# A change to a kernel

A Trainium2 kernel in raw Bass. Each change is traced through the code before it is run; then its result is given, and at the end why.

## The inputs

From the reference program:

~~~python
kernel_name = 'mk_decoder_postln_d1_seqx_r2_098e56'
~~~

The reference program's inputs, by name, type and shape:

~~~text
x: float32 [4, 1024, 512]
ctx_1024: float32 [4, 1024, 512]
mask_BxSxS2_ik1: int32 [4, 1024, 1024]
L0_attn_Wa: float32 [512, 16]
L0_attn_ba: float32 [16]
L0_attn_We: float32 [512, 16]
L0_attn_be: float32 [16]
L0_attn_Wi: float32 [512, 512]
L0_attn_Wo: float32 [512, 512]
L0_attn_Wv: float32 [512, 512]
L0_attn_Wout: float32 [512, 512]
L0_attn_chi: float32 [16]
L0_attn_beta_p: float32 [16]
L0_attn_iv_p: float32 [16]
L0_attn_ov_p: float32 [16]
L0_xattn_Wq: float32 [512, 512]
L0_xattn_bq: float32 [512]
L0_xattn_Wk: float32 [512, 512]
L0_xattn_bk: float32 [512]
L0_xattn_Wv: float32 [512, 512]
L0_xattn_bv: float32 [512]
L0_xattn_Wo: float32 [512, 512]
L0_xattn_bo: float32 [512]
L0_ffn_sim_matrix: float32 [512, 16]
L0_ffn_gates: float32 [16]
L0_ffn_q_proj: float32 [16, 512, 64]
L0_ffn_k_proj: float32 [16, 512, 64]
L0_ffn_v_proj: float32 [16, 512, 64]
L0_ffn_o_proj: float32 [16, 64, 512]
~~~

## The kernel

This version passes the check below. Parts that the changes do not touch are left out, as marked.

~~~python
import math
from contextlib import ExitStack
import concourse.bass as bass
from concourse import mybir
P = 128
B, S, D, H = 4, 1024, 512, 16
DH = D // H
KT = D // P
TT = S // P
CH = 512
NC_ = S // CH
PAIRS = H // 2
VW = DH + 2
EPS = 1e-5
# ... lines 15 to 20 stand in the diff
ACT = mybir.ActivationFunctionType
AX = mybir.AxisListType
F32 = mybir.dt.float32
# ... lines 24 to 27 left out
def attention_steps(masked):
    smax = lambda p: [("smax", p, h, t, c) for h in range(2) for t in range(TT) for c in range(NC_)]
    steps = [("Q", g, c) for g in range(KT) for c in range(NC_)]
    steps += [("K", 0, c) for c in range(NC_)]
    rest = [] if masked else [("EX",)] + [("AP", c) for c in range(NC_)]
# ... lines 33 to 81 stand in the diff
    ctx = ExitStack()
    with ctx:
        used = [0]
# ... lines 85 to 89 left out
        def sb(name, shape, dt=F32, at=None):
            n = wide[dt]
            for k in shape[1:]:
                n *= k
            if at is None:
                at = start + used[0]
                used[0] += -(-n // 64) * 64
                assert used[0] + 64 <= size, (name, used[0], size)
            t = nc.alloc_sbuf_tensor_at(f"{name}_{int(masked)}", shape, dt, offset=at)
            place[name] = at
            return t
        place = {}
        sem = lambda n: ctx.enter_context(nc.semaphore(f"{n}_{int(masked)}"))
        stack = sb("stack", [P, SLOTS, 4, S], F32R)
        x_hi = stack[:, 1, :, :]
        x_lo = stack[:, 2, :, :]
# ... lines 106 to 108 left out
        qk = sb("qk", [P, 4, S], F32R)
        v_ext = sb("v_ext", [P, TT, H, VW])
        w0 = sb("w0", [P, 2, KT, D], F32R)
        probs = sb("probs", [P, PRING, S])
# ... lines 113 to 122 stand in the diff
        stats = sb("stats", [P, 6])
        mv = sb("mv", [P, TT, 2])
        sd = sb("sd", [P, TT])
        rstd = sb("rstd", [P, TT])
        tmp = sb("tmp", [P, TT])
        xts = sb("xts", [P, 2, KT, P], at=place["u"])
        if masked:
            mask_q = sb("mask_q", [P, TT, S], BF16)
            mask_k = sb("mask_k", [P, TT, S], FP8)
            mstage = sb("mstage", [P, 2, CH], I32)
            eye8 = sb("eye8", [P, P], FP8)
# ... lines 134 to 142 left out
        else:
            apx = sb("apx", [P, NC_, CH])
# ... lines 145 to 154 left out
        psum = lambda n, shape: ctx.enter_context(nc.psum_tensor(f"{n}_{int(masked)}", shape, F32))
        work = [psum(f"work{b}", [P, CH]) for b in range(2)]
        scores = [psum(f"scores{b}", [P, S]) for b in range(2)]
        acc = psum("acc", [P, NC_, CH])
        const_in = sem("const_in")
        turn_sem = sem("turn_sem")
        setup = sem("setup")
        apart = sem("apart")
        work_full = [sem(f"work_full{b}") for b in range(2)]
        work_free = [sem(f"work_free{b}") for b in range(2)]
        stage_full = [sem(f"stage_full{b}") for b in range(2)]
        stage_free = sem("stage_free")
        chunk_ready = sem("chunk_ready")
        proj_done = sem("proj_done")
        group_split = sem("group_split")
        ones_set = sem("ones_set")
        stacked = [sem(f"stacked{s}") for s in range(SLOTS)]
        mrow_ready = sem("mrow_ready")
        mrow_in = [sem(f"mrow_in{s}") for s in range(SLOTS)]
        st_full = sem("st_full")
# ... lines 175 to 180 stand in the diff
        res_ready = sem("res_ready")
        ct_split = sem("ct_split")
        out_done = sem("out_done")
# ... lines 184 to 190 left out
        if masked:
# ... lines 192 to 194 left out
            maskk_ready = sem("maskk_ready")
# ... lines 196 to 198 left out
        else:
            gate_sum = sem("gate_sum")
            gate_exp = sem("gate_exp")
# ... lines 202 to 208 stand in the diff
        chunks += [("wv", 0), ("wv", 1), ("wo", 0), ("wo", 1)]
        NCH = len(chunks)
        chunk_no = {c: n for n, c in enumerate(chunks)}
        upto = lambda what: max(n for n, c in enumerate(chunks) if c[0] == what) + 1
        projections = ("wq", "wk", "wv", "wo")
# ... lines 214 to 220 stand in the diff
            n = use_no[step]
            eng.wait_ge(work_full[n % 2], i * PER + n // 2 + 1)
            return work[n % 2], work_free[n % 2]
        def alone(eng):
            eng.sem_inc(apart, 1)
        block = ctx.enter_context(nc.Block(f"layer{int(masked)}"))
        @block.sync
        def _(sp):
            consts = [(eye, io["eye"]), (neg_eye, io["neg_eye"]), (sel_den, io["sel_den"])]
# ... lines 230 to 238 left out
            else:
                sp.dma_start(sel_ap[:, :, :], io["sel_ap"]).then_inc(const_in, 16)
                sp.dma_start(wsm_raw[:, :, 0:H], io["wa"].rearrange("(k p) h -> p k h", p=P)).then_inc(const_in, 16)
                sp.dma_start(wsm_raw[:, :, H:2 * H], io["we"].rearrange("(k p) h -> p k h", p=P)).then_inc(const_in, 16)
                sp.dma_start(bsm[:, 0:H], io["ba"].partition_broadcast(P)).then_inc(const_in, 16)
                sp.dma_start(bsm[:, H:2 * H], io["be"].partition_broadcast(P)).then_inc(const_in, 16)
# ... lines 245 to 257 left out
            sp.wait_ge(setup, 3)
            with sp.Fori(0, B) as i:
                def load_chunk(n):
                    what, k = chunks[n]
                    sp.wait_ge(stage_free, 1 + i * NCH + max(n - 1, 0))
# ... lines 263 to 281 left out
                def stack_pair(p):
                    s = p % SLOTS
                    sp.wait_ge(group_split, i * KT + p // 2 + 1)
                    alone(sp)
                    if p >= SLOTS:
                        sp.wait_ge(st_full, 1 + i * H * TT + 2 * TT * (p - SLOTS + 1))
                    elif p > 0:
                        sp.wait_ge(proj_done, 1 + i * 4 + 3)
# ... lines 290 to 301 stand in the diff
                    sp.dma_start(stack[3 * DH:3 * DH + 1, p % SLOTS, 0:2, :].bitcast(F32),
                                 mrow[:, :].bitcast(F32)).then_inc(mrow_in[p % SLOTS], 16)
                for n in range(chunk_no[("wk", 0)]):
                    load_chunk(n)
                if masked:
# ... lines 307 to 322 stand in the diff
                        stack_pair(p + 2)
                    if p + 1 < PAIRS and p > 0:
                        max_row(p + 1)
                    if p == 5:
                        sp.wait_ge(group_split, i * KT + KT)
                        alone(sp)
# ... lines 329 to 331 left out
        def _(pool):
# ... lines 333 to 345 left out
            pool.drain().then_inc(setup, 1)
            with pool.Fori(0, B) as i:
                def split_chunk(n):
                    what, k = chunks[n]
                    hi, lo = chunk_parts(what, k)
                    if what == "x" and k == 0:
                        pool.wait_ge(st_full, 1 + i * H * TT)
# ... lines 353 to 365 stand in the diff
                    split(stage[:, n % 2, :], hi, lo).then_inc(stage_free, 1)
                    pool.drain()
                    pool.engine_nop().then_inc(chunk_ready, 1)
                def split_group(g):
# ... lines 370 to 376 stand in the diff
                            pool.wait_ge(work_free[n % 2], 1 + i * PER + n // 2 + 1)
                    if g == 1:
                        for c in range(NC_):
                            n = use_no[("K", KT - 1, c)]
                            pool.wait_ge(work_free[n % 2], 1 + i * PER + n // 2 + 1)
                    if g == 0:
                        pool.wait_ge(out_done, 1 + i * TT)
                    alone(pool)
                    split(q_raw[:, g, :], qk[:, 0, :], qk[:, 1, :])
# ... lines 386 to 394 left out
                pool.wait_ge(proj_done, 1 + i * 4 + 3)
# ... lines 396 to 399 left out
                pool.engine_nop().then_inc(ones_set, 1)
# ... lines 401 to 409 left out
                        pool.tensor_tensor(y[:, t, :], y[:, t, :], bo[:, :], ALU.add)
                        pool.drain()
                    pool.engine_nop().then_inc(bo_added, 1)
# ... lines 413 to 421 stand in the diff
                    part = lambda k: qk[:, t % 4, k * D:(k + 1) * D].rearrange("p (g n) -> p g n", g=KT)
                    split(q_raw[:, :, t * P:(t + 1) * P], part(0), part(1)).then_inc(ct_split, 1)
                    pool.drain()
        @block.tensor
        def _(pe):
            pe.wait_ge(setup, 3)
            pe.wait_ge(const_in, 16 * (7 if masked else 27))
            with pe.Fori(0, B) as i:
                def parts(out, hi_l, lo_l, hi_r, lo_r):
                    for k in range(KT):
                        for n, (a, b) in enumerate(((hi_l, hi_r), (hi_l, lo_r), (lo_l, hi_r))):
                            last = pe.matmul(out, a(k), b(k), start=(k == 0 and n == 0),
                                             stop=(k == KT - 1 and n == 2))
# ... lines 435 to 491 stand in the diff
                                     lambda k: x_hi[:, k, c * CH:(c + 1) * CH],
                                     lambda k: x_lo[:, k, c * CH:(c + 1) * CH])
                    elif kind == "V":
                        t = step[1]
                        if t == 0:
# ... lines 497 to 503 stand in the diff
                                         lambda k: x_lo[:, k, t * P:(t + 1) * P],
                                         lambda k: wsm[:, 0, k, :], lambda k: wsm[:, 1, k, :])
                    elif kind == "AP":
                        pe.wait_ge(gate_ready, i + 1)
                        for t in range(TT // NC_):
                            last = pe.matmul(bank[0:H, t * P:(t + 1) * P],
                                             gate[:, step[1] * (TT // NC_) + t, 0:H], eye[:, :],
                                             start=True, stop=True)
                    elif kind == "smax":
                        _, p, h, t, c = step
                        if h == 0 and t == 0 and c == 0:
                            smax_ready(p)
                        s = p % SLOTS
                        last = pe.matmul(bank[:, :], stack[0:3 * DH, s, h, t * P:(t + 1) * P],
                                         stack[0:3 * DH, s, 2 + h, c * CH:(c + 1) * CH], start=True, stop=True)
                    elif kind == "mneg":
                        pe.wait_ge(mm_ready, i * PAIRS + step[1] + 1)
                        last = pe.matmul(bank[0:2 * TT, 0:P], mm[:, :], neg_eye[:, :], start=True, stop=True)
                    elif kind == "apx":
                        _, p, c = step
                        pe.wait_ge(ap_ready, (i + 1) * NC_)
# ... lines 525 to 533 stand in the diff
                            for t in range(TT):
                                last = pe.matmul(bank[a:a + DH, h // 4:h // 4 + 1], v_ext[:, t, h, 0:DH],
                                                 ones[:, :], start=(t == 0), stop=(t == TT - 1))
                    elif kind == "RZ":
                        pe.wait_ge(vm_ready, i + 1)
                        pe.wait_ge(chunk_ready, i * NCH + upto("wo"))
                        last = parts(bank[:, :], lambda k: vm[:, 0, k, :], lambda k: vm[:, 1, k, :],
                                     lambda k: w0[:, 0, k, :], lambda k: w0[:, 1, k, :])
                    elif kind == "out":
                        t = step[1]
                        if t == 0:
                            pe.wait_ge(chunk_ready, i * NCH + upto("wo"))
                        pe.wait_ge(ct_split, 1 + i * TT + t + 1)
                        last = parts(bank[:, :], lambda k: qk[:, t % 4, k * P:(k + 1) * P],
                                     lambda k: qk[:, t % 4, D + k * P:D + (k + 1) * P],
                                     lambda k: w0[:, 0, k, :], lambda k: w0[:, 1, k, :])
                    elif kind == "xt":
# ... lines 551 to 553 left out
                        for k in range(KT):
                            last = pe.transpose(bank[:, k * P:(k + 1) * P], y[:, t, k * P:(k + 1) * P], eye[:, :])
                    elif kind == "pad":
                        last = pe.matmul(bank[0:2 * TT, 0:P], mm[:, :], neg_eye[:, :], start=True, stop=True)
                    last.then_inc(work_full[n % 2], 1)
                    if step in (("Q", KT - 1, NC_ - 1), ("K", KT - 1, NC_ - 1), ("V", TT - 1), ("out", TT - 1)):
                        pe.drain().then_inc(proj_done, 1)
# ... lines 561 to 563 left out
        def _(act):
# ... lines 565 to 574 left out
            with act.Fori(0, B) as i:
                for step in steps:
                    kind = step[0]
                    if kind in ("Q", "K"):
                        _, g, c = step
# ... lines 580 to 591 left out
                    elif kind == "EX":
                        act.wait_ge(gate_sum, i + 1)
                        act.activation(gate[:, :, :], gate[:, :, :], ACT.Exp, scale=-1.0).then_inc(gate_exp, 1)
                    elif kind == "AP":
                        bank, free = wait_full(act, i, step)
                        c = step[1]
                        act.activation(ap_t[0:H, c * CH:(c + 1) * CH], bank[0:H, :], ACT.Copy).then_inc(free, 1)
                        act.drain().then_inc(ap_ready, 1)
                    elif kind == "mneg":
                        bank, free = wait_full(act, i, step)
                        p = step[1]
                        if p > 0:
                            s = (p - 1) % SLOTS
                            act.wait_ge(mrow_in[s], (i * len(pair_slots[s]) + pair_slots[s].index(p - 1) + 1) * 16)
                        act.activation(mrow[:, :], bank[0:2 * TT, 0:P], ACT.Copy).then_inc(free, 1)
                        act.drain().then_inc(mrow_ready, 1)
                    elif kind == "apx":
                        bank, free = wait_full(act, i, step)
                        _, p, c = step
                        act.wait_ge(u_ready, 1 + (i * PAIRS + p) * NC_)
                        act.activation(apx[:, c, :], bank[:, :], ACT.Copy).then_inc(free, 1)
                        act.drain().then_inc(apx_ready, 1)
                    elif kind == "RZ":
                        bank, free = wait_full(act, i, step)
                        act.activation(rz[:, :], bank[:, :], ACT.Copy).then_inc(free, 1)
                        act.drain().then_inc(rz_ready, 1)
                    elif kind == "pad":
                        bank, free = wait_full(act, i, step)
# ... lines 620 to 633 stand in the diff
                            act.wait_ge(var_ready, i + 1)
                            act.activation(sd[:, :], tmp[:, :], ACT.Sqrt).then_inc(sd_ready, 1)
# ... lines 636 to 648 left out
            act.wait_ge(stored, 1 + B * 16)
            for b in range(2):
# ... lines 651 to 657 stand in the diff
                dve.memset(v_ext[:, :, :, DH:VW], 1.0)
                dve.tensor_scalar(eye8[:, :], eye[:, :], 16384.0, None, ALU.mult, saturate=False)
            else:
                dve.memset(v_ext[:, :, :, DH + 1:VW], 1.0)
# ... lines 662 to 682 left out
                for k in range(KT):
                    dve.tensor_scalar(y[:, k, :], wo_as_is[:, k, :], turn[:, 5, k:k + 1], None, ALU.mult)
                dve.drain()
                for k in range(KT):
                    dve.scalar_tensor_tensor(out=y[:, k, :], in0=wo_swapped[:, k, :], scalar=turn[:, 7, k:k + 1],
                                             in1=y[:, k, :], op0=ALU.mult, op1=ALU.add)
                dve.drain().then_inc(turn_sem, 1)
# ... lines 690 to 695 stand in the diff
                            dve.wait_ge(xt_stored[b], 1 + i * (TT // 2) * 16)
                    for c in range(NC_):
                        if masked:
                            dve.tensor_copy(u[:, c, :], acc[:, c, :]).then_inc(u_ready, 1)
                        else:
                            dve.wait_ge(apx_ready, (i * PAIRS + p) * NC_ + c + 1)
                            dve.tensor_tensor(u[:, c, :], acc[:, c, :], apx[:, c, :], ALU.mult).then_inc(u_ready, 1)
                def maxima(p):
                    if p > 0:
                        n = use_no[("mneg", p - 1)]
                        dve.wait_ge(work_full[n % 2], i * PER + n // 2 + 1)
                    alone(dve)
                    dve.drain()
                    m = mx[:, p % 2, :].rearrange("p (n c) -> p n c", c=NC_)
                    if masked:
                        dve.tensor_tensor(mm[:, :], m[:, :, 0], m[:, :, 1], ALU.max)
                        dve.drain()
                        dve.tensor_scalar(mm[:, :], mm[:, :], ABSENT, None, ALU.max).then_inc(mm_ready, 1)
                    else:
                        dve.tensor_tensor(mm[:, :], m[:, :, 0], m[:, :, 1], ALU.max).then_inc(mm_ready, 1)
                for step in steps:
                    kind = step[0]
                    if step == ("Q", 0, 0) and masked:
                        for t in range(TT):
                            for c in range(NC_):
                                n = NC_ * t + c
                                dve.wait_ge(mstage_full[n % 2], (i * NC_ * TT + n // 2 + 1) * 16)
                                dve.tensor_scalar(mask_q[:, t, c * CH:(c + 1) * CH], mstage[:, n % 2, :], 0,
                                                  MASKED, ALU.is_equal, ALU.mult).then_inc(mstage_free, 1)
                        dve.drain()
# ... lines 726 to 732 stand in the diff
                                dve.wait_ge(mstage_full[n % 2], (i * NC_ * TT + n // 2 + 1) * 16)
                                alone(dve)
                                dve.tensor_scalar(mask_k[:, t, c * CH:(c + 1) * CH], mstage[:, n % 2, :], 0,
                                                  MASKED / 16384.0, ALU.is_equal, ALU.mult, saturate=False).then_inc(mstage_free, 1)
                        dve.drain().then_inc(maskk_ready, 1)
                    if kind == "V":
                        t = step[1]
                        bank, free = wait_full(dve, i, step)
                        val = bank[:, :].rearrange("p (h d) -> p h d", h=H)
                        if masked:
                            dve.tensor_tensor(v_ext[:, t, :, 0:DH], val,
                                              bv[:, :].rearrange("p (h d) -> p h d", h=H), ALU.add).then_inc(free, 1)
                        else:
                            dve.tensor_tensor(v_ext[:, t, :, 0:DH], val,
                                              gate[:, t, H:2 * H].unsqueeze(2).to_broadcast([P, H, DH]),
                                              ALU.mult).then_inc(free, 1)
                    elif kind == "EX":
# ... lines 750 to 761 left out
                        dve.tensor_copy(v_ext[:, :, :, DH:DH + 1], gate[:, :, H:2 * H].unsqueeze(3))
                    elif kind == "smax":
                        _, p, h, t, c = step
                        bank, free = wait_full(dve, i, step)
                        j = (h * TT + t) * NC_ + c
                        if masked:
                            alone(dve)
                            dve.tensor_tensor_reduce(bank[:, :], bank[:, :], mask_q[:, t, c * CH:(c + 1) * CH],
                                                     1.0, -3e38, ALU.add, ALU.max,
# ... lines 771 to 777 stand in the diff
                        dve.tensor_scalar(vmean[:, :], bank[:, 0:KT], 1.0 / S, None, ALU.mult).then_inc(free, 1)
                        dve.drain()
                        wide_mean = vmean[:, :].unsqueeze(2).to_broadcast([P, KT, P])
                        dve.tensor_copy(vm[:, 0, :, :], wide_mean)
                        dve.drain()
# ... lines 783 to 818 stand in the diff
                        if t == 0:
                            dve.wait_ge(res_in, i * 16 + 16)
# ... lines 821 to 825 left out
                        if t == TT - 1:
# ... lines 827 to 839 left out
                            for q in range(TT):
                                dve.tensor_scalar(y[:, q, :], y[:, q, :], mv[:, q, 0:1], rstd[:, q:q + 1],
                                                  ALU.subtract, ALU.mult).then_inc(x_ready, 1)
E = 16
HD = 64
WIDE = E * HD
FK = WIDE // P
RING = 4
INV = HD ** -0.5
XC = 256
def ffn_steps():
    steps = [("LG",)] + [("proj", w, t) for w in range(6) for t in range(TT)]
# ... lines 852 to 867 left out
def expert_layer(nc, io):
    steps = ffn_steps()
    PER = len(steps) // RING
    use_no = {s: n for n, s in enumerate(steps)}
    ctx = ExitStack()
    with ctx:
# ... lines 874 to 877 left out
        def sb(name, shape, dt=F32, at=None):
            n = 4
            for k in shape[1:]:
                n *= k
            if at is None:
                at = start + used[0]
                used[0] += -(-n // 64) * 64
                assert used[0] + 64 <= size, (name, used[0], size)
            place[name] = at
            return nc.alloc_sbuf_tensor_at(f"{name}_e", shape, dt, offset=at)
        place = {}
        sem = lambda n: ctx.enter_context(nc.semaphore(f"{n}_e"))
# ... lines 890 to 898 left out
        part = sb("part", [P, HD])
# ... lines 900 to 904 left out
        eye = sb("eye", [P, P])
# ... lines 906 to 928 left out
        bank_of = [ctx.enter_context(nc.psum_tensor(f"work{b}_e", [P, CH], F32)) for b in range(RING)]
        const_in = sem("const_in")
        setup = sem("setup")
# ... lines 932 to 934 left out
        work_free = [sem(f"work_free{b}") for b in range(RING)]
# ... lines 936 to 943 left out
        proj_done = sem("proj_done")
# ... lines 945 to 968 left out
        def wait_full(eng, i, step):
            n = use_no[step]
            eng.wait_ge(work_full[n % RING], i * PER + n // RING + 1)
            return bank_of[n % RING], work_free[n % RING]
        def alone(eng):
            eng.sem_inc(apart, 1)
        block = ctx.enter_context(nc.Block("experts"))
        @block.sync
        def _(sp):
# ... lines 978 to 1010 left out
        def _(pool):
# ... lines 1012 to 1028 left out
        def _(pe):
# ... lines 1030 to 1105 left out
        def _(act):
# ... lines 1107 to 1116 left out
            with act.Fori(0, B) as i:
                for step in steps:
# ... lines 1119 to 1137 left out
                    elif kind == "score":
# ... lines 1139 to 1141 left out
                        act.activation(prob[:, qt % 2, c * CH:c * CH + keys(qt, c)], bank[:, 0:keys(qt, c)], ACT.Exp,
                                       scale=INV, bias=nmax[:, qt, 0:1], accum_out=total[:, qt, c:c + 1])\
                           .then_inc(free, 1)
                        act.drain().then_inc(prob_ready, 1)
                    elif kind == "prob_t":
                        _, qt, c = step
# ... lines 1148 to 1152 left out
                    elif kind == "mixed_t":
                        _, qt, g = step
# ... lines 1155 to 1167 left out
        def _(dve):
# ... lines 1169 to 1207 left out
            with dve.Fori(0, B) as i:
                for step in steps:
# ... lines 1210 to 1269 left out
                    elif kind == "proj":
                        _, w, t = step
                        bank, free = wait_full(dve, i, step)
                        prod = weighted[:, t % 2, :]
                        dve.tensor_tensor(prod.rearrange("p (e d) -> p e d", d=HD),
                                          bank[:, :].rearrange("p (e d) -> p e d", d=HD),
                                          rw[:, t, (w % 2) * 8:(w % 2) * 8 + 8].unsqueeze(2)
                                          .to_broadcast([P, 8, HD]), ALU.mult).then_inc(free, 1)
# ... lines 1278 to 1287 left out
                    elif kind == "score":
                        _, qt, c = step
# ... lines 1290 to 1321 left out
                    elif kind == "mixed_t":
                        _, qt, g = step
# ... lines 1324 to 1326 left out
                        dve.tensor_tensor(dst(1), bank_of[n % RING][:, :], dst(0).bitcast(F32), ALU.subtract)\
                           .then_inc(work_free[n % RING], 1)
                        dve.drain().then_inc(lo_ready, 1)
                    elif kind == "out":
# ... lines 1331 to 1337 left out
                        if t == TT - 1:
# ... lines 1339 to 1349 left out
                            dve.tensor_tensor(rstd[:, :], rstd[:, :], sd[:, :], ALU.mult)
                            dve.drain()
                            for q in range(TT):
                                dve.tensor_scalar(y[:, q, :], y[:, q, :], mv[:, q, 0:1], rstd[:, q:q + 1],
                                                  ALU.subtract, ALU.mult).then_inc(y_ready, 1)
def constants():
    import numpy as np
# ... lines 1357 to 1367 stand in the diff
    for p in range(PAIRS):
        for h in range(2):
            ap[2 * p + h, p, 64 * h:64 * h + DH + 1] = 1.0
            ap[H, p, 64 * h + DH + 1] = 1.0
    return {"eye": eye, "neg_eye": -eye, "sel_den1": sel[False], "sel_den2": sel[True], "sel_ap": ap, "sign": sign,
            "causal": np.where(np.arange(P)[None, :] > np.arange(P)[:, None], np.float32(-1e30), np.float32(0)),
            "lower": np.tril(np.ones((E, E), np.float32), -1)}
# ... lines 1375 to 1377 left out
def program(nc, ins, out):
# ... lines 1379 to 1381 left out
    attention(nc, False, dict(
        q_src=ins["x_t"], kv_src=ins["x_t"], res=ins["x"], wq=ins["L0_attn_Wi"], wk=ins["L0_attn_Wo"],
        wv=ins["L0_attn_Wv"], wo=ins["L0_attn_Wout"], wo_swapped=ins["Wout_swapped"],
# ... lines 1385 to 1387 left out
        sel_den=ins["sel_den1"], sel_ap=ins["sel_ap"], sign=ins["sign"]))
    attention(nc, True, dict(
# ... lines 1390 to 1392 left out
        sel_den=ins["sel_den2"]))
    expert_layer(nc, dict(
        src_t=x2_t, res=x2, sim=ins["L0_ffn_sim_matrix"], gates=ins["L0_ffn_gates"], wq=ins["q_proj_t"],
        wk=ins["k_proj_t"], wv=ins["v_proj_t"], wo=ins["o_proj"], out=out, eye=ins["eye"],
        causal=ins["causal"], lower=ins["lower"]))
def kernel(**inputs):
# ... lines 1399 to 1418 left out
    ins = {name: nc.dram_tensor(name, a.shape, mybir.dt.from_np(a.dtype), kind="ExternalInput").ap()
# ... lines 1420 to 1424 left out
~~~

## The check

Each version is built for the chip and then run in the instruction-level simulator with its race detector on. The run must end, and the outputs must be finite and agree with the reference within bounds. A version can fail by a data race, a semaphore race, a deadlock, NaN or inf, wrong values, a read of memory that it has not written, or a refusal by the build. The simulator fills memory that was never written with NaN and refuses most reads of bytes that still belong to an earlier tile.

## Change 1, to the kernel above

~~~diff
--- before.py
+++ after.py
@@ -15,6 +15,7 @@
 SCALE = DH ** -0.5
 MASKED = -57344.0 * 16384.0
 ABSENT = -1e8
+STACK_DMAS = 6
 SLOTS = 3
 PRING = 4
 ALU = mybir.AluOpType
@@ -33,49 +34,63 @@
     rest += [("K", g, c) for g in range(1, KT) for c in range(NC_)] + [("V", t) for t in range(TT)]
     first = smax(0)
     lead = 6
-    every = -(-len(first) // (len(rest) - lead))
+    every = -(-len(first) // (len(rest) - lead - 1))
     for n, step in enumerate(rest):
+        if n == len(rest) - 1:
+            steps += first + [("mneg", 0)]
         steps.append(step)
         if n >= lead:
             steps += first[:every]
             first = first[every:]
-    steps += first
     if masked:
         steps.append(("CS",))
-    steps.append(("mneg", 0))
+    GAPS = 4
+    ahead = [m for p in range(1, PAIRS) for m in smax(p)]
+    left = 0
+    due = []
     for p in range(PAIRS):
-        extra = [[] for _ in range(TT)]
-        if p == 0:
-            ahead = smax(1) + smax(2)
-            for kt in range(TT):
-                extra[kt] += ahead[8 * kt:8 * kt + 8]
-            extra[5].append(("mneg", 1))
-        else:
-            extra[1] += [("den", p - 1, c) for c in range(NC_)]
-            if 2 <= p + 1 < PAIRS:
-                extra[2].append(("mneg", p + 1))
-            if p + 2 < PAIRS:
-                ahead = smax(p + 2)
-                for kt in range(1, TT):
-                    extra[kt] += ahead[5 * (kt - 1):5 * kt]
-        if masked:
-            if p == 2:
-                extra[3].append(("RZ",))
-        else:
-            extra[6] += [("apx", p, c) for c in range(NC_)]
+        extra = {}
+        if p > 0:
+            extra[7] = [("den", p - 1)]
+            extra[11] = [("bc", p - 1, 0)]
+            extra[13] = [("bc", p - 1, 1)]
+        if masked and p == 2:
+            extra[15] = [("RZ",)]
+        if not masked:
+            extra[20] = [("apx", p, 0)]
+            extra[22] = [("apx", p, 1)]
         for kt in range(TT):
-            steps.append(("st", p, kt))
-            steps += extra[kt]
-        steps.append(("tail", p))
-    steps += [("den", PAIRS - 1, c) for c in range(NC_)]
+            before = (p, kt - 1) if kt else (p - 1, TT - 1)
+            work = [("st", p, kt, h) for h in range(2)] + [("pv", *before, c) for c in range(NC_)]
+            for g in range(GAPS):
+                if work[g][1] >= 0:
+                    steps.append(work[g])
+                n = GAPS * kt + g
+                steps += extra.get(n, [])
+                if due:
+                    left += 1
+                    if left >= 3:
+                        steps.append(due.pop(0))
+                        left = 0
+                rate = (0 if n < GAPS else 2 if n % 2 else 1) if p == 0 else 1
+                for _ in range(rate):
+                    if ahead:
+                        m = ahead.pop(0)
+                        steps.append(m)
+                        if m[2:] == (1, TT - 1, NC_ - 1):
+                            due.append(("mneg", m[1]))
+                            left = 0
+    assert not ahead and not due
+    steps += [("pv", PAIRS - 1, TT - 1, c) for c in range(NC_)]
+    steps += [("den", PAIRS - 1)] + [("bc", PAIRS - 1, c) for c in range(NC_)]
     steps += [("out", t) for t in range(TT)]
     steps += [("xt", t) for t in range(TT)]
-    if sum(s[0] not in ("st", "tail") for s in steps) % 2:
+    if sum(s[0] not in ("st", "pv") for s in steps) % 2:
         steps.append(("pad",))
     return steps
 def attention(nc, masked, io):
     steps = attention_steps(masked)
-    uses = [s for s in steps if s[0] not in ("st", "tail")]
+    uses = [s for s in steps if s[0] not in ("st", "pv")]
     PER = len(uses) // 2
     use_no = {s: n for n, s in enumerate(uses)}
     pair_slots = [[p for p in range(PAIRS) if p % SLOTS == s] for s in range(SLOTS)]
@@ -113,10 +128,10 @@
         w1 = sb("w1", [P, 2, KT, D], F32R, at=place["probs"])
         stage = sb("stage", [P, 2, S])
         u = sb("u", [P, NC_, CH])
-        r = sb("r", [P, CH])
+        r = sb("r", [P, TT, 2])
         eye = sb("eye", [P, P])
         neg_eye = sb("neg_eye", [P, P])
-        sel_den = sb("sel_den", [P, P])
+        sel_den = sb("sel_den", [P, 2])
         mx = sb("mx", [P, 2, 2 * TT * NC_])
         mm = sb("mm", [P, 2 * TT])
         mrow = sb("mrow", [2 * TT, P], F32R)
@@ -175,6 +190,7 @@
         p_full = sem("p_full")
         pv_done = sem("pv_done")
         u_ready = sem("u_ready")
+        r_ready = sem("r_ready")
         ctx_done = sem("ctx_done")
         mm_ready = sem("mm_ready")
         res_in = sem("res_in")
@@ -202,7 +218,7 @@
             gate_ready = sem("gate_ready")
             ap_ready = sem("ap_ready")
             apx_ready = sem("apx_ready")
-        chunks = [("wq", 0), ("wq", 1)] + [("x", k) for k in range(KT)] + [("wk", 0), ("wk", 1)]
+        chunks = [("x", k) for k in range(KT)] + [("wq", 0), ("wq", 1), ("wk", 0), ("wk", 1)]
         if masked:
             chunks += [("x2", k) for k in range(KT)]
         before_group0 = len(chunks)
@@ -214,7 +230,7 @@
         def chunk_parts(what, k):
             if what in ("x", "x2"):
                 return x_hi[:, k, :], x_lo[:, k, :]
-            w = w1 if what == "wk" else w0
+            w = w1 if what in ("wq", "wv") else w0
             half = lambda part: w[:, part, 2 * k:2 * k + 2, :].rearrange("p k n -> p (k n)")
             return half(0), half(1)
         def wait_full(eng, i, step):
@@ -290,12 +306,10 @@
                     alone(sp)
                     for h in range(2):
                         a = DH * ((2 * p + h) % 4)
-                        for j, part in enumerate((0, 1, 0)):
-                            sp.dma_start(stack[DH * j:DH * (j + 1), s, h, :].bitcast(F32),
-                                         qk[a:a + DH, part, :].bitcast(F32)).then_inc(stacked[s], 16)
-                        for j, part in enumerate((2, 2, 3)):
-                            sp.dma_start(stack[DH * j:DH * (j + 1), s, 2 + h, :].bitcast(F32),
-                                         qk[a:a + DH, part, :].bitcast(F32)).then_inc(stacked[s], 16)
+                        for j, (first, step) in enumerate(((0, 2), (1, 1), (0, 3))):
+                            sp.dma_start(stack[DH * j:DH * (j + 1), s, h:h + 3:2, :].bitcast(F32),
+                                         qk[a:a + DH, first:first + step + 1:step, :].bitcast(F32))\
+                              .then_inc(stacked[s], 16)
                 def max_row(p):
                     sp.wait_ge(mrow_ready, i * PAIRS + p + 1)
                     alone(sp)
@@ -307,16 +321,16 @@
                     load_masks(io["mask_q"], 0)
                 for n in range(chunk_no[("wk", 0)], before_group0):
                     load_chunk(n)
-                stack_pair(0)
                 for n in range(before_group0, NCH - 2):
                     load_chunk(n)
+                stack_pair(0)
                 if masked:
                     load_masks(io["mask_k"], NC_ * TT)
                 stack_pair(1)
+                max_row(0)
                 for n in range(NCH - 2, NCH):
                     load_chunk(n)
                 stack_pair(2)
-                max_row(0)
                 max_row(1)
                 for p in range(1, PAIRS):
                     if p + 2 < PAIRS and p > 0:
@@ -353,13 +367,13 @@
                     if what == "x2" and k == 0:
                         pool.wait_ge(proj_done, 1 + i * 4 + 1)
                     if what == "wq" and k == 0:
+                        pool.wait_ge(pv_done, 1 + i * PAIRS * TT)
+                    if what == "wk" and k == 0:
                         pool.wait_ge(proj_done, 1 + i * 4)
-                    if what == "wk" and k == 0:
-                        pool.wait_ge(pv_done, 1 + i * PAIRS * TT)
                     if what == "wv" and k == 0:
                         pool.wait_ge(proj_done, 1 + i * 4 + 1)
                     if what == "wo" and k == 0:
-                        pool.wait_ge(proj_done, 1 + i * 4 + 3)
+                        pool.wait_ge(proj_done, 1 + i * 4 + 2)
                     nth = [m for m in range(NCH) if m % 2 == n % 2].index(n) + 1
                     pool.wait_ge(stage_full[n % 2], (i * (NCH // 2) + nth) * 16)
                     alone(pool)
@@ -370,7 +384,7 @@
                     if g > 0:
                         for p in (2 * g - 2, 2 * g - 1):
                             s = p % SLOTS
-                            pool.wait_ge(stacked[s], (i * len(pair_slots[s]) + pair_slots[s].index(p) + 1) * 12 * 16)
+                            pool.wait_ge(stacked[s], (i * len(pair_slots[s]) + pair_slots[s].index(p) + 1) * STACK_DMAS * 16)
                     else:
                         for step in [("Q", 0, c) for c in range(NC_)] + [("K", 0, c) for c in range(NC_)]:
                             n = use_no[step]
@@ -413,9 +427,9 @@
                 for t in range(TT):
                     if t == 0:
                         for s in range(SLOTS):
-                            pool.wait_ge(stacked[s], (i + 1) * len(pair_slots[s]) * 12 * 16)
+                            pool.wait_ge(stacked[s], (i + 1) * len(pair_slots[s]) * STACK_DMAS * 16)
                     if t % (TT // NC_) == 0:
-                        pool.wait_ge(ctx_done, i * PAIRS * NC_ + (PAIRS - 1) * NC_ + t // (TT // NC_) + 1)
+                        pool.wait_ge(ctx_done, i * NC_ + t // (TT // NC_) + 1)
                     if t >= 4:
                         pool.wait_ge(out_done, 1 + i * TT + t - 3)
                     alone(pool)
@@ -435,57 +449,57 @@
                     return last
                 def smax_ready(p):
                     s = p % SLOTS
-                    pe.wait_ge(stacked[s], (i * len(pair_slots[s]) + pair_slots[s].index(p) + 1) * 12 * 16)
-                def pv(p, kt):
-                    for h in range(2):
-                        pe.wait_ge(p_full, i * H * TT + 2 * (p * TT + kt) + h + 1)
-                    if kt == 0:
-                        pe.wait_ge(u_ready, 1 + (i * PAIRS + p) * NC_)
-                    for c in range(NC_):
+                    pe.wait_ge(stacked[s], (i * len(pair_slots[s]) + pair_slots[s].index(p) + 1) * STACK_DMAS * 16)
+                for step in steps:
+                    kind = step[0]
+                    if kind == "st":
+                        _, p, kt, h = step
+                        s = p % SLOTS
+                        if kt == 0 and h == 0:
+                            pe.wait_ge(mrow_in[s], (i * len(pair_slots[s]) + pair_slots[s].index(p) + 1) * 16)
+                            if p == 1:
+                                pe.wait_ge(ones_set, i + 1)
+                            if p == 0 and masked:
+                                pe.wait_ge(maskk_ready, i + 1)
+                        n = 2 * (p * TT + kt) + h
+                        if n >= 2:
+                            pe.wait_ge(p_full, i * H * TT + n - 1)
+                        for c in range(NC_):
+                            last = pe.matmul(scores[n % 2][:, c * CH:(c + 1) * CH],
+                                             stack[0:3 * DH + 1, s, 2 + h, kt * P:(kt + 1) * P],
+                                             stack[0:3 * DH + 1, s, h, c * CH:(c + 1) * CH],
+                                             start=True, stop=not masked)
+                            if masked:
+                                last = pe.matmul(scores[n % 2][:, c * CH:(c + 1) * CH], eye8[:, :],
+                                                 mask_k[:, kt, c * CH:(c + 1) * CH], start=False, stop=True)
+                        last.then_inc(st_full, 1)
+                        continue
+                    if step in (("CS",), ("pv", 0, 0, 0)):
+                        for t in (TT - 2, TT - 1):
+                            n = use_no[("V", t)]
+                            pe.wait_ge(work_free[n % 2], 1 + i * PER + n // 2 + 1)
+                    if kind == "pv":
+                        _, p, kt, c = step
+                        if c == 0:
+                            pe.wait_ge(p_full, i * H * TT + 2 * (p * TT + kt) + 2)
+                            if kt == 0:
+                                pe.wait_ge(u_ready, 1 + (i * PAIRS + p) * NC_)
                         for h in range(2):
                             n = 2 * (p * TT + kt) + h
                             last = pe.matmul(acc[64 * h:64 * h + VW, c, :], v_ext[:, kt, 2 * p + h, :],
                                              probs[:, n % PRING, c * CH:(c + 1) * CH],
                                              start=(kt == 0), stop=(kt == TT - 1), skip_group_check=True)
-                    last.then_inc(pv_done, 1)
-                for step in steps:
-                    kind = step[0]
-                    if kind == "st":
-                        _, p, kt = step
-                        s = p % SLOTS
-                        if kt == 0:
-                            pe.wait_ge(mrow_in[s], (i * len(pair_slots[s]) + pair_slots[s].index(p) + 1) * 16)
-                            if p == 1:
-                                pe.wait_ge(ones_set, i + 1)
-                            if p == 0 and masked:
-                                pe.wait_ge(maskk_ready, i + 1)
-                        for h in range(2):
-                            n = 2 * (p * TT + kt) + h
-                            if n >= 2:
-                                pe.wait_ge(p_full, i * H * TT + n - 1)
-                            for c in range(NC_):
-                                last = pe.matmul(scores[n % 2][:, c * CH:(c + 1) * CH],
-                                                 stack[0:3 * DH + 1, s, 2 + h, kt * P:(kt + 1) * P],
-                                                 stack[0:3 * DH + 1, s, h, c * CH:(c + 1) * CH],
-                                                 start=True, stop=not masked)
-                                if masked:
-                                    last = pe.matmul(scores[n % 2][:, c * CH:(c + 1) * CH], eye8[:, :],
-                                                     mask_k[:, kt, c * CH:(c + 1) * CH], start=False, stop=True)
-                            last.then_inc(st_full, 1)
-                        if kt > 0:
-                            pv(p, kt - 1)
-                        continue
-                    if kind == "tail":
-                        pv(step[1], TT - 1)
+                        if c == NC_ - 1:
+                            last.then_inc(pv_done, 1)
                         continue
                     n = use_no[step]
                     bank = work[n % 2]
                     pe.wait_ge(work_free[n % 2], 1 + i * PER + n // 2)
                     if kind in ("Q", "K"):
                         _, g, c = step
-                        w = w0 if kind == "Q" else w1
+                        w = w1 if kind == "Q" else w0
                         if g == 0 and c == 0:
-                            pe.wait_ge(chunk_ready, i * NCH + (upto("x") if kind == "Q" else
+                            pe.wait_ge(chunk_ready, i * NCH + (upto("wq") if kind == "Q" else
                                                                before_group0))
                         last = parts(bank[:, :], lambda k: w[:, 0, k, g * P:(g + 1) * P],
                                      lambda k: w[:, 1, k, g * P:(g + 1) * P],
@@ -497,7 +511,7 @@
                             pe.wait_ge(chunk_ready, i * NCH + upto("wv"))
                         last = parts(bank[:, :], lambda k: x_hi[:, k, t * P:(t + 1) * P],
                                      lambda k: x_lo[:, k, t * P:(t + 1) * P],
-                                     lambda k: w0[:, 0, k, :], lambda k: w0[:, 1, k, :])
+                                     lambda k: w1[:, 0, k, :], lambda k: w1[:, 1, k, :])
                     elif kind == "EX":
                         for t in range(TT):
                             last = parts(bank[:, t * 2 * H:(t + 1) * 2 * H], lambda k: x_hi[:, k, t * P:(t + 1) * P],
@@ -525,9 +539,20 @@
                         last = pe.matmul(bank[:, :], sel_ap[:, p, :], ap_t[:, c * CH:(c + 1) * CH],
                                          start=True, stop=True)
                     elif kind == "den":
+                        p = step[1]
+                        pe.wait_ge(u_ready, 1 + (i * PAIRS + p + 1) * NC_)
+                        for t in range(TT):
+                            at = t * P % CH
+                            last = pe.matmul(bank[:, 2 * t:2 * t + 2], u[:, t * P // CH, at:at + P], sel_den[:, :],
+                                             start=True, stop=True)
+                    elif kind == "bc":
                         _, p, c = step
-                        pe.wait_ge(u_ready, 1 + (i * PAIRS + p) * NC_ + c + 1)
-                        last = pe.matmul(bank[:, :], sel_den[:, :], u[:, c, :], start=True, stop=True)
+                        pe.wait_ge(r_ready, i * PAIRS + p + 1)
+                        for t in range(TT // NC_):
+                            for h in range(2):
+                                last = pe.matmul(bank[64 * h:64 * h + DH, t * P:(t + 1) * P],
+                                                 r[:, c * (TT // NC_) + t, h:h + 1].to_broadcast([P, DH]),
+                                                 eye[:, :], start=True, stop=True)
                     elif kind == "CS":
                         for h in range(H):
                             a = DH * (h % 4)
@@ -620,14 +645,13 @@
                         alone(act)
                         act.drain().then_inc(free, 1)
                     elif kind == "st":
-                        _, p, kt = step
-                        for h in range(2):
-                            n = 2 * (p * TT + kt) + h
-                            act.wait_ge(st_full, 1 + i * H * TT + n + 1)
-                            if n >= PRING:
-                                act.wait_ge(pv_done, 1 + i * PAIRS * TT + p * TT + kt - PRING // 2 + 1)
-                            act.activation(probs[:, n % PRING, :], scores[n % 2][:, :], ACT.Exp,
-                                           scale=SCALE).then_inc(p_full, 1)
+                        _, p, kt, h = step
+                        n = 2 * (p * TT + kt) + h
+                        act.wait_ge(st_full, 1 + i * H * TT + n + 1)
+                        if n >= PRING:
+                            act.wait_ge(pv_done, 1 + i * PAIRS * TT + p * TT + kt - PRING // 2 + 1)
+                        act.activation(probs[:, n % PRING, :], scores[n % 2][:, :], ACT.Exp,
+                                       scale=SCALE).then_inc(p_full, 1)
                     elif kind == "xt":
                         t = step[1]
                         if t == 0:
@@ -651,7 +675,7 @@
                 act.wait_ge(xt_stored[b], 1 + B * (TT // 2) * 16)
         @block.vector
         def _(dve):
-            dve.memset(acc[:, :, :], 0.0).then_inc(setup, 1)
+            dve.memset(acc[:, :, :], 1e-30 if masked else 0.0).then_inc(setup, 1)
             dve.wait_ge(const_in, 16 * (7 if masked else 27))
             if masked:
                 dve.memset(ones[:, :], 1.0)
@@ -690,6 +714,8 @@
             dve.drain().then_inc(setup, 1)
             with dve.Fori(0, B) as i:
                 def take_sums(p):
+                    alone(dve)
+                    dve.drain()
                     dve.wait_ge(pv_done, 1 + i * PAIRS * TT + (p + 1) * TT)
                     if p == 0:
                         for b in range(2):
@@ -726,7 +752,7 @@
                         dve.tensor_reduce(none[:, :], mask_q[:, :, :], AX.X, ALU.max)
                         dve.drain()
                         dve.tensor_scalar(none[:, :], none[:, :], -1.0, None, ALU.is_lt)
-                    if step == ("st", 0, 0) and masked:
+                    if step == ("st", 0, 0, 0) and masked:
                         for t in range(TT):
                             for c in range(NC_):
                                 n = NC_ * (TT + t) + c
@@ -771,7 +797,7 @@
                                                      mx[:, p % 2, j:j + 1]).then_inc(free, 1)
                         else:
                             dve.tensor_reduce(mx[:, p % 2, j:j + 1], bank[:, :], AX.X, ALU.max).then_inc(free, 1)
-                        if (h, t, c) == (1, TT - 1, NC_ - 1) and p < 2:
+                        if (h, t, c) == (1, TT - 1, NC_ - 1):
                             maxima(p)
                     elif kind == "CS":
                         bank, free = wait_full(dve, i, step)
@@ -783,36 +809,30 @@
                         dve.tensor_tensor(vm[:, 1, :, :], wide_mean, vm[:, 0, :, :].bitcast(F32), ALU.subtract)
                         dve.drain().then_inc(vm_ready, 1)
                     elif kind == "st":
-                        _, p, kt = step
-                        if kt == 0 and p > 0:
-                            take_sums(p - 1)
-                            if 2 <= p + 1 < PAIRS:
-                                maxima(p + 1)
-                        if kt == 4 and p == PAIRS - 1 and masked:
+                        if step == ("st", PAIRS - 1, 4, 0) and masked:
                             dve.wait_ge(bo_added, i + 1)
                             dve.wait_ge(rz_ready, i + 1)
                             for t in range(TT):
                                 dve.scalar_tensor_tensor(out=y[:, t, :], in0=rz[:, :], scalar=none[:, t:t + 1],
                                                          in1=y[:, t, :], op0=ALU.mult, op1=ALU.add)
-                    elif kind == "tail" and step[1] == PAIRS - 1:
-                        take_sums(PAIRS - 1)
+                    elif kind == "pv":
+                        if step[2:] == (TT - 1, NC_ - 1):
+                            take_sums(step[1])
                     elif kind == "den":
+                        bank, free = wait_full(dve, i, step)
+                        dve.reciprocal(r[:, :, :].rearrange("p t h -> p (t h)"), bank[:, 0:2 * TT]).then_inc(free, 1)
+                        dve.drain().then_inc(r_ready, 1)
+                    elif kind == "bc":
                         _, p, c = step
                         bank, free = wait_full(dve, i, step)
-                        alone(dve)
-                        dve.drain()
-                        if masked:
-                            dve.tensor_scalar(r[:, :], bank[:, :], 1e-30, None, ALU.max).then_inc(free, 1)
-                            dve.drain()
-                            dve.reciprocal(r[:, :], r[:, :])
-                        else:
-                            dve.reciprocal(r[:, :], bank[:, :]).then_inc(free, 1)
-                        dve.drain()
                         for h in range(2):
                             a = DH * ((2 * p + h) % 4)
                             last = dve.tensor_tensor(q_raw[a:a + DH, p // 2, c * CH:(c + 1) * CH],
-                                                     u[64 * h:64 * h + DH, c, :], r[64 * h:64 * h + DH, :], ALU.mult)
-                        dve.drain().then_inc(ctx_done, 1)
+                                                     u[64 * h:64 * h + DH, c, :], bank[64 * h:64 * h + DH, :],
+                                                     ALU.mult)
+                        last.then_inc(free, 1)
+                        if p == PAIRS - 1:
+                            dve.drain().then_inc(ctx_done, 1)
                     elif kind == "out":
                         t = step[1]
                         bank, free = wait_full(dve, i, step)
@@ -1357,11 +1377,10 @@
     eye = np.eye(P, dtype=np.float32)
     sel = {}
     for masked in (False, True):
-        m = np.zeros((P, P), np.float32)
+        m = np.zeros((P, 2), np.float32)
         for h in range(2):
-            m[64 * h + DH, 64 * h:64 * h + 64] = 1.0
-            if not masked:
-                m[64 * h + DH + 1, 64 * h:64 * h + 64] = 1.0
+            m[64 * h + DH, h] = 1.0
+            m[64 * h + DH + (2 if masked else 1), h] = 1.0
         sel[masked] = m
     sign = np.where(np.arange(P) % DH < DH // 2, 1.0, -1.0).astype(np.float32).reshape(P, 1)
     ap = np.zeros((H + 1, PAIRS, P), np.float32)
~~~

### Trace

1. Hunks in order.
- `STACK_DMAS = 6`.
- `attention_steps`: `st` is split per head; `pv` and `bc` are new steps; `den` is one per pair; `mneg 0` moves before the last V; smax steps are paced from `ahead`.
- `r` becomes [P, TT, 2], `sel_den` [P, 2]; new semaphore `r_ready`.
- `chunks`: x before wq. `chunk_parts`: wq, wv go to `w1` (at `place["probs"]`), wk, wo to `w0`.
- `stack_pair`: 3 DMAs per head. SP order: `stack_pair(0)` later, `max_row(0)` earlier.
- Pool: waits before wq, wk, wo; `stacked`, `ctx_done` counts.
- PE: `st`, `pv`, `den`, `bc`, a wait on V evacuation, operands w0/w1.
- ACT: `st` per head.
- DVE: `acc` seed 1e-30, drain in `take_sums`, `maxima` for every p, `den`, `bc`.
- `constants`: selector rows.

2. Step list. Unmasked `rest` has 17 steps, `every = ceil(32/10) = 4`; masked 14, `ceil(32/7) = 5`. `first` is empty by n=13 and n=12, so `mneg 0` stands before V7. `ahead` holds 224. p=0 takes none for n<4, then 14·2+14·1 = 42: smax(1) ends at n=25, `mneg 1` at n=28. Later pairs take 32: the first 22 finish smax(p+1) at n=21, `mneg p+1` at n=24, the last 10 start smax(p+2). p=6 finishes smax(7); 42+160+22 = 224, and the assert holds.

3. Stack DMAs. (first, step) = (0,2), (1,1), (0,3) read parts {0,2}, {1,2}, {0,3} into `h:h+3:2` = {h, h+2}: q gets 0,1,0 and k gets 2,2,3, the old layout. Six DMAs per pair match `STACK_DMAS * 16`.

4. Does the Pool split of wv into `w1` overwrite wq while Q reads it? It waits `proj_done >= 1 + i*4 + 1`, which with the base of 1 is the drain after `("Q", KT-1, NC_-1)`. Ordered. wo into `w0` waits +2, the drain after the last K, which read `w0`; in the masked layer K is also wk's last reader. wk into `w0` waits `1 + i*4`, the previous `out`; `RZ` precedes that drain. wq into `w1` waits `pv_done >= 1 + i*64`, the last `probs` read; the Exp writes precede it through `p_full`.

5. `probs` aliases `w1`, now read by V matmuls. The first Exp waits `st_full >= 1 + i*128 + 1`, raised by the `st` matmul issued after V7. The Trainium skill page "TensorE: Matmul & The Clock Gate" states that matmuls start and end in program order, so V7's reads are complete by then.

6. Deadlock at the head? SP: chunks through wv, `stack_pair(0)` (needs `group_split` 1), `stack_pair(1)` (needs `proj_done` +3, after V7), `max_row(0)`. PE's first smax(0) waits for `stacked[0]`; it depends on the Q0/K0 evacuations and the wv loads, whose `stage_free` needs only splits up to `before_group0`−1. No cycle shows. `st 0` waits `mrow_in[0]`: `mneg 0` precedes V7, and `max_row(0)` follows `stack_pair(1)`, which needs only V7. smax(2) starts at p=0, n=25: SP loads wo (splits wait on K done), then `stack_pair(2)` with `group_split` 2, needing `stacked` of pairs 0, 1. Pool's ordering, lines 386 to 409, is left out.

7. Steady state. `stack_pair(p+2)` for p≥1 waits `st_full` of all pair p−1; smax(p+2) starts at n=22 of pair p. SP reaches it after `max_row(p)`, which needs `mneg p` from pair p−1 (n=24; n=28 for p=1). `max_row(p+1)` follows `mneg p+1` at n=24, before `st p+1`. ACT's `mneg p` waits `mrow_in` of p−1, met earlier. `ones_set` is awaited at `st 1`; slots 1 and 2 alias x, and smax reads only rows 0:96.

8. `mx` and `mm`. smax(p+2) rewrites `mx[:, p%2]` a whole pair after `maxima(p)` on the same engine, with drains between. `maxima(p)` waits for `mneg p−1` to finish reading `mm`. In `maxima(p+1)` the `dve.drain()` precedes the read of `mx`.

9. `acc` and `u`. `pv(p-1, 7, c)` stands at n=2,3 of pair p; `take_sums(p-1)` follows on DVE with `pv_done >= 1 + i*64 + p*8`. `pv(p,0,0)` at n=6 waits `u_ready >= 1 + (i*8+p)*2`, both copies. Unmasked, `apx p` at n=20, 22 is ready in time. `den p-1` (n=7) waits for both `u` halves. Does `take_sums(p)` overwrite `u` while PE's `den p−1` reads it? DVE's `den` step waits `work_full` for that matmul earlier in its queue; the `bc` reads of `u` are closed by the new `dve.drain()`.

10. `r`. The reciprocal writes `r`, the drain raises `r_ready`, PE `bc` waits `i*8+p+1`. The next write, `den p+1`, comes after DVE's `wait_full` of `bc p 1`, so PE has finished reading.

11. `den` values. out[q, h] sums `u` over rows with `sel_den`. The matmul contracts all 128 rows, including 34..63 and 98..127, which only the memset wrote and which are finite. Masked: rows 64h+32 and 64h+34. Does `start` wipe the 1e-30 in row 34? The Trainium skill page "PSUM — Partial Sum Buffer" says it clears bits, not data, and partitions beyond the output keep their data; `pv` writes rows 0..33 only. The denominator is sum + 1e-30; a fully masked row gives 0·1e30 = 0, finite. Unmasked: rows 32 and 33 as before, and the seed 0.0 is unchanged. Eight groups in one bank each set start and stop on disjoint columns, and nothing accumulates.

12. `bc` values. `r[:, t, h]` broadcast to [128, 32] as lhsT against `eye` gives out[m, q] = r[q], at partitions 64h..64h+32, columns t·128. DVE reads exactly those, one PSUM input with one SBUF input; the old code also wrote partition `a` from inputs at 64h. The stationary operand has step 0; the Trainium skill does not say whether an fp32 weight load with step 0 is accepted. Both matmuls contract rows 0..127, so no differing row tiles share the bank.

13. `q_raw` and `ctx_done`. `ctx_done` rises twice per batch, matching `i*NC_ + t//4 + 1`; the drain covers earlier pairs' writes. Does `bc p` overwrite group p//2 before Pool splits it? `bc p` follows `den p`, hence `pv p`, `st p`, `stacked`, `group_split`. Ordered transitively.

14. `v_ext`. `CS` and `pv(0,0,0)` wait `work_free` for V6, V7. `mneg 0` lies between them, plus smax steps unmasked, so both may use one bank; each count still names its own use. Earlier V writes precede these in DVE's queue, as does the `EX` copy into column DH.

15. `maxima(0)` now precedes V7 on DVE, and `mneg 0` waits `mm_ready`; PE stalls only until DVE finishes smax(0). SP's p==5 block reloads the residual after `group_split`; lines 329 to 331 and 401 to 409 are left out.

16. Weighing. No printed line yields a certain fault. The riskiest new accesses are Exp writing `probs` over wv, closed by `act.wait_ge(st_full, 1 + i * H * TT + n + 1)`, and the wo split, closed by `proj_done, 1 + i * 4 + 2`. The step-0 stationary operand is the open point for the build. The forecast is a pass.

Verdict before the run: it passes the check (chance of passing: 66 in 100).

### Result

The version passed the check.

## Why change 1 passed

A near version failed with a data race:

~~~text
RaceCondition: Single-core race (core 0)
WRITE(u_1_5992) without proper synchronization with prior op READ(u_1_5992) which is DVE instruction #2127, but this WRITE is only synchronized with DVE instructions through #2126.
Prior Instruction I-12427 : DVE TensorTensor wait:S[work_full1_1]>=R[DVE_tmp_12421] out=[dt.float32@q_raw_1_5984_set+3072:[[4096, 32], [1, 512]]] in=[dt.float32@u_1_5992_set:[[1024, 32], [1, 512]], dt.float32@work1_1_set:[[512, 32], [1, 512]]] op=AluOpType.mult 
Current Instruction I-12449 : DVE TensorCopy wait:S[pv_done_1]>=R[DVE_tmp_12446] out=[dt.float32@u_1_5992_set:[[1024, 128], [1, 512]]] in=[dt.float32@acc_1_set:[[1024, 128], [1, 512]]]  update:S[u_ready_1]++1
~~~

From that version to this one:

~~~diff
--- before.py
+++ after.py
@@ -322,7 +322,7 @@
                 for n in range(chunk_no[("wk", 0)], before_group0):
                     load_chunk(n)
-                stack_pair(0)
                 for n in range(before_group0, NCH - 2):
                     load_chunk(n)
+                stack_pair(0)
                 if masked:
                     load_masks(io["mask_k"], NC_ * TT)
@@ -715,4 +715,6 @@
             with dve.Fori(0, B) as i:
                 def take_sums(p):
+                    alone(dve)
+                    dve.drain()
                     dve.wait_ge(pv_done, 1 + i * PAIRS * TT + (p + 1) * TT)
                     if p == 0:
~~~

The weakest place was `u` on VectorE: `take_sums` writes it from `acc` after the `bc` multiplies read it. Before the change, `dve.drain().then_inc(ctx_done, 1)` followed every such multiply; it now runs only `if p == PAIRS - 1`.

The near version lacked the `dve.drain()` that opens `take_sums`. Its message names that pair in the masked layer. I-12427 is a `bc` multiply: `q_raw` offset 3072 is group 3 and `u` starts at offset 0, so likely p=6, c=0, h=0. I-12449 is `dve.tensor_copy(u[:, c, :], acc[:, c, :])`, likely `take_sums(7)`, whose `pv_done` wait orders it after TensorE and, through it, after DVE instructions only up to #2126, one short of that read.

For earlier pairs the drain in `maxima` stands between read and write. `ahead` is spent in pair 6, so pair 7 has none. In the unmasked layer the wait on `apx_ready` likely supplies the order, since each `apx` matmul waits `work_free` for the bank that `bc` released.

The rule comes from the message: queue order on VectorE does not order a write after an earlier read. The Trainium skill page "VectorE: DVE Perf Modes" measures stale data only for read-after-write, so harm on the chip is unsettled (not run).

The trace in hindsight. Step 9 decided it: the `bc` reads of `u` "are closed by the new `dve.drain()`". Step 16 left that access out of its riskiest ones.

Step 14 is false in "plus smax steps unmasked". Unmasked, `first` is empty at n=13 and V6 is n=15, so only `mneg 0` intervenes; the masked list has two smax steps there. V6 and V7 share a bank in both, so the conclusion stands.

The result settles step 12's doubt for build and simulator: the step-0 stationary operand is accepted; the chip is not run. Step 6's "needs only V7" is false in the masked layer: before `stack_pair(1)` SP's queue holds `load_masks(io["mask_k"], NC_ * TT)`, whose staged chunks DVE takes only at `("st", 0, 0, 0)`; the run ended, so no cycle follows. Step 6 also rested on Pool's left-out order, and step 15's "reloads the residual" was a guess.

To carry over. When a change makes a per-trip `drain` conditional or respreads steps, list each buffer that one engine reads and later rewrites, and find the drain or wait between them on every trip. Check the last trip apart, where a helper's incidental drain may no longer run.
